# A change to a kernel

A Trainium2 kernel in raw Bass. Each change is traced through the code before it is run; then its result is given, and at the end why.

## The inputs

From the reference program:

~~~python
kernel_name = 'mk_gnn_resnorm_d1_gnn_r32_f2fc92'
~~~

The reference program's inputs, by name, type and shape:

~~~text
x: float32 [3125, 160]
src: int32 [103125]
dst: int32 [103125]
edge_attr_4: float32 [103125, 4]
edge_attr_64: float32 [103125, 64]
node_vec1: float32 [3125, 1]
L0_gnn_lin1_ws: float32 [64, 64]
L0_gnn_lin1_wv: float32 [32, 32]
L0_gnn_fc_w1: float32 [64, 64]
L0_gnn_fc_w2: float32 [64, 224]
L0_gnn_sc_ws: float32 [64, 96]
L0_gnn_sc_wv: float32 [32, 32]
L0_gnn_lin2_ws: float32 [96, 96]
L0_gnn_lin2_wv: float32 [128, 32]
~~~

## The kernel

This version passes the check below.

~~~python
import math
import numpy as np
import concourse.bass as bass
from concourse import mybir
from concourse.alu_op_type import AluOpType as ALU
F32 = mybir.dt.float32
I32 = mybir.dt.int32
ACT = mybir.ActivationFunctionType
AX = mybir.AxisListType
P = 128
S_CH, V_CH = 64, 32
FEAT = S_CH + 3 * V_CH
HID = 64
W_COLS = 2 * S_CH + 3 * V_CH
O_S = 96
O_ALL = O_S + 3 * V_CH
COMP = 4
WINDOW = 32
PROD = 2 * S_CH + 9 * V_CH
TILES = 7
UNIT = TILES * P
STEPS = [(0, 1), (2, 3), (4, 5), (6,)]
GROUPS = [(ab, ts) for ts in STEPS for ab in (0, 1)]
NG = len(GROUPS)
ORDER = [(ab, t) for ab, ts in GROUPS for t in ts]
SLOTS = len(ORDER)
FIRST = [sum(len(ts) for _, ts in GROUPS[:g]) for g in range(NG)]
HALF = FIRST[4]
HALF_COLS = 4 * P
C_W1 = 0
C_W2 = C_W1 + P
C_L1S = C_W2 + W_COLS
C_L1V = C_L1S + S_CH
C_SCS = C_L1V + 3 * V_CH
C_SCV = C_SCS + O_S
C_A = C_SCV + 3 * V_CH
C_V = C_A + P
C_C = C_V + 3 * O_ALL
W_PACK = C_C + V_CH
CROSS = [(0, 2, -1, 1), (1, 0, -1, 2), (1, 2, 1, 0), (2, 0, 1, 1), (0, 1, 1, 2), (2, 1, -1, 0)]
def build(nc, xs_d, xv_d, x_d, src_d, dst_tiles_d, dst_units_d, attr_d, edges_d, node_d, weights_d, out_d, n_nodes):
    node_tiles = math.ceil((n_nodes + 1) / P)
    NN = node_tiles * P
    n_units = dst_units_d.shape[0]
    pairs = n_units // 2
    last_base = NN - WINDOW
    last_rows = n_nodes - (node_tiles - 1) * P
    max_passes = math.ceil((n_nodes + 1) / WINDOW)
    assert n_nodes <= last_base and 0 < last_rows <= P
    sb = lambda name, shape, dt=F32: nc.alloc_sbuf_tensor(name, shape, dt)
    sem = nc.alloc_semaphore
    weights = sb("weights", [P, W_PACK])
    cross_neg = sb("cross_neg", [3 * V_CH, V_CH])
    node_attr = sb("node_attr", [P, node_tiles])
    attr = sb("attr", [P, pairs * SLOTS * COMP])
    rel = sb("rel", [P, pairs * SLOTS])
    dst_tiles = sb("dst_tiles", [P, pairs * SLOTS], I32)
    dst_units = sb("dst_units", [n_units, UNIT], I32)
    edges = sb("edges", [P, UNIT])
    index = [sb("index0", [P, HALF], I32), sb("index1", [P, SLOTS - HALF], I32)]
    ident = sb("ident", [P, P])
    ones = sb("ones", [P, P])
    iota = sb("iota", [P, WINDOW])
    window_step = sb("window_step", [P, 1])
    sums_a = sb("sums_a", [P, 3 * NN])
    sums_v = sb("sums_v", [3 * V_CH, 6 * NN])
    lo = sb("lo", [n_units, 1])
    hi = sb("hi", [n_units, 1])
    span = sb("span", [n_units, 1], I32)
    span_windows = sb("span_windows", [n_units, 1], I32)
    passes = sb("passes", [n_units, 1])
    diag = sb("diag", [n_units, 2 * n_units])
    unit_rows = sb("unit_rows", [P, 2 * n_units])
    pair_passes = sb("pair_passes", [P, pairs])
    total = sb("total", [P, 1])
    base_i = sb("base_i", [P, n_units], I32)
    passes_i = sb("passes_i", [P, pairs + 1], I32)
    ARENA = 2 * NN + node_tiles * FEAT
    arena = sb("arena", [P, ARENA])
    xs = arena[0:S_CH, 0:NN]
    xv = arena[0:3 * V_CH, NN:2 * NN]
    h_all = arena[:, 2 * NN:].rearrange("p (i c) -> p i c", c=FEAT)
    at = [0]
    def cut(n):
        at[0] += n
        assert at[0] <= ARENA
        return arena[:, at[0] - n:at[0]]
    products = cut(4 * 2 * PROD).rearrange("p (g t c) -> p g t c", g=4, t=2)
    selector = cut(SLOTS * P)
    gathered = cut(SLOTS * FEAT).rearrange("p (j c) -> p j c", c=FEAT)
    sums_sb = cut(2 * PROD).rearrange("p (u c) -> p u c", u=2)
    hidden = cut(UNIT)
    onehot = cut(HALF * WINDOW)
    y_all = h_all
    small = sb("small", [P, 2 * O_S + 2 * FEAT + 2 * 6])
    gate_sb = small[:, 0:2 * O_S].rearrange("p (s c) -> p s c", s=2)
    stage_y = small[:, 2 * O_S:2 * O_S + 2 * FEAT].rearrange("p (s c) -> p s c", s=2)
    bn = small[:, 2 * O_S + 2 * FEAT:].rearrange("p (s c) -> p s c", s=2)
    moments = sb("moments", [P, node_tiles * 2])
    rstd = sb("rstd", [P, node_tiles])
    banks = [nc.alloc_psum_tensor(f"bank{i}", [P, 512], F32) for i in range(8)]
    w_ps = banks[0:4]
    sums_ps = banks[4:6]
    turned_ps = banks[6]
    hidden_ps = banks[7]
    turned = turned_ps[:, :]
    table = nc.dram_tensor("h_table", [NN, FEAT], F32, kind="Internal").ap()
    s_weights = sem("weights_loaded")
    s_nodes = sem("node_attr_loaded")
    s_x = [sem(f"x_loaded{i}") for i in range(2)]
    s_dstu = sem("dst_units_loaded")
    s_dstt = sem("dst_tiles_loaded")
    s_attr = sem("attr_loaded")
    s_const = sem("constants_made")
    s_const_step = sem("constant_steps")
    s_lin1 = sem("lin1_scaled")
    s_out_w = sem("output_weights_scaled")
    s_h_mm = sem("h_multiplied")
    s_h_sb = sem("h_scaled")
    s_table = sem("table_stored")
    s_diag = sem("unit_diagonals_made")
    s_rows = sem("unit_rows_multiplied")
    s_ctl = sem("loop_counts_ready")
    s_chain = sem("vector_step_done")
    s_rel = sem("window_moved")
    s_edges = sem("edges_loaded")
    s_index = [sem("index0_loaded"), sem("index1_loaded")]
    s_gather = [sem(f"tile{j}_gathered") for j in range(SLOTS)]
    s_slot = sem("gather_slots_free")
    s_hid_mm = sem("hidden_multiplied")
    s_hid = sem("hidden_ready")
    s_w = sem("mlp_weights_ready")
    s_prod = sem("products_ready")
    s_onehot = sem("onehot_ready")
    s_sel = sem("selector_ready")
    s_agg = sem("group_summed")
    s_copied = [sem("sums_a_copied"), sem("sums_b_copied")]
    s_turned = sem("sums_transposed")
    s_added = sem("sums_added")
    s_zeroed = sem("accumulators_zeroed")
    s_xr = sem("x_rows_loaded")
    s_fin = sem("output_multiplied")
    s_gate = sem("gate_ready")
    s_yv = sem("residual_ready")
    s_mom = sem("moments_ready")
    s_std = sem("std_ready")
    s_norm = sem("rows_normalised")
    s_out = sem("output_stored")
    def w_of(rows, col, n):
        return weights[rows[0]:rows[1], col:col + n]
    def passes_of(eng, v):
        return eng.value_load(passes_i[0:1, bass.ds(v, 1)], min_val=1, max_val=max_passes)
    def counted(eng, reg):
        return eng.snap(reg, min_val=0, max_val=pairs * max_passes)
    X_SPLIT = (0, 13 * P, NN)
    with nc.Block() as block:
        @block.sync
        def _(sp):
            sp.dma_start(weights[:, :], weights_d).then_inc(s_weights, 16)
            sp.dma_start(dst_units[:, :], dst_units_d).then_inc(s_dstu, 16)
            for k in range(2):
                a, b = X_SPLIT[k:k + 2]
                sp.dma_start(xs[:, a:b], xs_d[:, a:b]).then_inc(s_x[k], 16)
                sp.dma_start(xv[:, a:b], xv_d[:, a:b]).then_inc(s_x[k], 16)
            sp.dma_start(attr[:, :], attr_d).then_inc(s_attr, 16)
            for a, b in ((0, 9), (9, 17), (17, node_tiles)):
                sp.wait_ge(s_h_sb, b)
                sp.dma_start(table[a * P:b * P, :].rearrange("(i p) c -> p i c", p=P),
                             h_all[:, a:b, :]).then_inc(s_table, 16)
            sp.wait_ge(s_ctl, 1)
            with sp.register("sync_iteration") as reg:
                sp.reg_mov(reg, 0)
                with sp.Fori(0, pairs) as v:
                    n = passes_of(sp, v)
                    with sp.Fori(0, n):
                        it = counted(sp, reg)
                        sp.wait_ge(s_hid_mm, it * 2)
                        sp.dma_start(edges[:, :], edges_d[bass.ds(v, 1), :, :].rearrange("a p n -> (a p) n"))\
                          .then_inc(s_edges, 16)
                        for half, (a, b) in enumerate(((0, HALF), (HALF, SLOTS))):
                            for j in range(a, b):
                                sp.wait_ge(s_gather[j], it * 16)
                            sp.dma_start(index[half][:, :],
                                         src_d[bass.ds(v, 1), :, a:b].rearrange("a p n -> (a p) n"))\
                              .then_inc(s_index[half], 16)
                        sp.reg_add(reg, reg, 1)
                it = counted(sp, reg)
                sp.wait_ge(s_hid_mm, it * 2)
                sp.dma_start(edges[:, :], edges_d[pairs - 1, :, :]).then_inc(s_edges, 16)
                sp.wait_ge(s_added, it * 2 + 2)
                sp.dma_start(xs, xs_d).then_inc(s_x[0], 16)
                sp.dma_start(xv, xv_d).then_inc(s_x[1], 16)
            full = node_tiles - 1
            sp.dma_start(y_all[:, 0:full, :], x_d[0:full * P, :].rearrange("(i p) c -> p i c", p=P))\
              .then_inc(s_xr, 16)
            sp.dma_start(y_all[0:last_rows, full, :], x_d[full * P:n_nodes, :]).then_inc(s_xr, 16)
            for a, b in ((0, 8), (8, 16), (16, full)):
                sp.wait_ge(s_norm, b)
                sp.dma_start(out_d[a * P:b * P, :].rearrange("(i p) c -> p i c", p=P), y_all[:, a:b, :])\
                  .then_inc(s_out, 16)
            sp.wait_ge(s_norm, node_tiles)
            sp.dma_start(out_d[full * P:n_nodes, :], y_all[0:last_rows, full, :]).then_inc(s_out, 16)
            sp.wait_ge(s_out, 4 * 16)
        @block.gpsimd
        def _(pool):
            pool.memset(ones[:, :], 1.0).then_inc(s_const, 1)
            pool.memset(ident[:, :], 0.0).then_inc(s_const_step, 1)
            pool.wait_ge(s_const_step, 1)
            pool.affine_select(out=ident[:, :], in_=ident[:, :], compare_op=ALU.not_equal, fill=1.0, base=0,
                               pattern=[[-1, P]], channel_multiplier=1).then_inc(s_const, 1)
            pool.iota(iota[:, :], pattern=[[1, WINDOW]], base=0, channel_multiplier=0,
                      allow_small_or_imprecise_dtypes=True).then_inc(s_const, 1)
            pool.memset(sums_v[:, :], 0.0).then_inc(s_zeroed, 1)
            pool.wait_ge(s_table, 3 * 16)
            pool.wait_ge(s_ctl, 1)
            with pool.register("pool_iteration") as reg:
                pool.reg_mov(reg, 0)
                with pool.Fori(0, pairs) as v:
                    n = passes_of(pool, v)
                    with pool.Fori(0, n):
                        it = counted(pool, reg)
                        for g, (ab, ts) in enumerate(GROUPS):
                            if g % 4 == 0:
                                pool.wait_ge(s_index[g // 4], it * 16 + 16)
                            pool.wait_ge(s_prod, it * NG + (g + 1))
                            pool.sem_inc(s_slot, 1)
                            for j in range(FIRST[g], FIRST[g] + len(ts)):
                                col = j - (g // 4) * HALF
                                pool.wait_ge(s_table, 3 * 16)
                                pool.indirect_dma_start(
                                    out=gathered[:, j, :], out_offset=None, in_=table,
                                    in_offset=bass.IndirectOffsetOnAxis(ap=index[g // 4][:, col:col + 1], axis=0))\
                                    .then_inc(s_gather[j], 16)
                        pool.reg_add(reg, reg, 1)
        @block.scalar
        def _(act):
            act.dma_start(node_attr[:, :], node_d).then_inc(s_nodes, 16)
            act.dma_start(dst_tiles[:, :], dst_tiles_d).then_inc(s_dstt, 16)
            act.wait_ge(s_nodes, 16)
            for i in range(node_tiles):
                act.wait_ge(s_h_mm, i + 1)
                nc.scalar.activation(h_all[:, i, :], w_ps[i % 4][:, 0:FEAT], ACT.Copy, scale=node_attr[:, i:i + 1])\
                  .then_inc(s_h_sb, 1)
            def silu(k, half, first):
                a, b = ((0, HALF_COLS), (HALF_COLS, UNIT))[half]
                act.wait_ge(s_hid_mm, k * 2 + (half + 1))
                if not first:
                    act.wait_ge(s_w, (k - 1) * NG + 4 * (half + 1))
                nc.scalar.activation(hidden[:, a:b], hidden_ps[:, 0:b - a], ACT.Silu, scale=1 / math.sqrt(HID))\
                  .then_inc(s_hid, 1)
            act.wait_ge(s_table, 3 * 16)
            silu(0, 0, True)
            silu(0, 1, True)
            act.wait_ge(s_ctl, 1)
            n_it = act.value_load(passes_i[0:1, pairs:pairs + 1], min_val=pairs, max_val=pairs * max_passes)
            with act.Fori(0, n_it) as it:
                silu(it + 1, 0, False)
                silu(it + 1, 1, False)
                for u in (0, 1):
                    act.wait_ge(s_agg, it * NG + (2 * NG - 1 + u))
                    act.wait_ge(s_turned, it * 2 + (u + 1))
                    nc.scalar.activation(sums_sb[:, u, :], sums_ps[u][:, 0:PROD], ACT.Copy)\
                      .then_inc(s_copied[u], 1)
            for i in range(node_tiles):
                rows = last_rows if i == node_tiles - 1 else P
                act.wait_ge(s_fin, i + 1)
                if i >= 2:
                    act.wait_ge(s_yv, i - 1)
                nc.scalar.activation(gate_sb[0:rows, i % 2, :], w_ps[i % 4][0:rows, 0:O_S], ACT.Sigmoid,
                                     scale=node_attr[0:rows, i:i + 1]).then_inc(s_gate, 1)
            act.wait_ge(s_mom, node_tiles + 1)
            nc.scalar.activation(rstd[:, :], rstd[:, :], ACT.Sqrt).then_inc(s_std, 1)
        @block.vector
        def _(dve):
            chain = [0]
            def link(ins):
                chain[0] += 1
                ins.then_inc(s_chain, 1)
                dve.wait_ge(s_chain, chain[0])
            def scale(rows, col, n, by):
                w = w_of(rows, col, n)
                return nc.vector.tensor_scalar(w, w, by, None, ALU.mult)
            dve.sem_inc(s_prod, NG)
            dve.wait_ge(s_weights, 16)
            scale((0, S_CH), C_L1S, S_CH, 1 / math.sqrt(S_CH))
            scale((0, 3 * V_CH), C_L1V, 3 * V_CH, 1 / math.sqrt(V_CH)).then_inc(s_lin1, 1)
            dve.wait_ge(s_dstu, 16)
            nc.vector.tensor_reduce(lo[:, :], dst_units[:, :], AX.X, ALU.min)
            link(nc.vector.tensor_reduce(hi[:, :], dst_units[:, :], AX.X, ALU.max))
            link(nc.vector.tensor_tensor(span[:, :], hi[:, :], lo[:, :], ALU.subtract))
            link(nc.vector.tensor_scalar(span_windows[:, :], span[:, :], int(math.log2(WINDOW)), None,
                                         ALU.logical_shift_right))
            link(nc.vector.tensor_scalar(passes[:, :], span_windows[:, :], 1.0, None, ALU.add))
            dve.wait_ge(s_const, 3)
            eye = ident[0:n_units, 0:n_units]
            nc.vector.tensor_scalar(diag[:, 0:n_units], eye, lo[:, 0:1], None, ALU.mult)
            nc.vector.tensor_scalar(diag[:, n_units:], eye, passes[:, 0:1], None, ALU.mult).then_inc(s_diag, 1)
            dve.wait_ge(s_rows, 1)
            link(nc.vector.tensor_copy(unit_rows[:, :], hidden_ps[:, 0:2 * n_units]))
            by_pair = unit_rows[:, n_units:].rearrange("p (v u) -> p v u", u=2)
            link(nc.vector.tensor_tensor(pair_passes[:, :], by_pair[:, :, 0], by_pair[:, :, 1], ALU.max))
            link(nc.vector.tensor_reduce(total[:, :], pair_passes[:, :], AX.X, ALU.add))
            nc.vector.tensor_copy(base_i[:, :], unit_rows[:, 0:n_units])
            nc.vector.tensor_copy(passes_i[:, 0:pairs], pair_passes[:, :])
            link(nc.vector.tensor_copy(passes_i[:, pairs:], total[:, :]))
            dve.sem_inc(s_ctl, 1)
            dve.wait_ge(s_dstt, 16)
            rel_v = rel[:, :].rearrange("p (v j) -> p v j", j=SLOTS)
            dst_v = dst_tiles[:, :].rearrange("p (v j) -> p v j", j=SLOTS)
            starts = unit_rows[:, 0:n_units].rearrange("p (v u) -> p v u", u=2)
            for u in (0, 1):
                quads = slice(0, 12)
                r = rel_v[:, :, quads].rearrange("p v (q u t) -> p v q u t", u=2, t=2)[:, :, :, u, :]
                d = dst_v[:, :, quads].rearrange("p v (q u t) -> p v q u t", u=2, t=2)[:, :, :, u, :]
                m = starts[:, :, u:u + 1].rearrange("p v (a b) -> p v a b", b=1).to_broadcast([P, pairs, 3, 2])
                nc.vector.tensor_tensor(r, d, m, ALU.subtract)
            link(nc.vector.tensor_tensor(rel_v[:, :, 12:14], dst_v[:, :, 12:14], starts, ALU.subtract))
            dve.sem_inc(s_rel, 1)
            c = 1 / math.sqrt(HID) / math.sqrt(16.0)
            scale((0, S_CH), C_SCS, O_S, 1 / math.sqrt(S_CH))
            scale((0, 3 * V_CH), C_SCV, 3 * V_CH, 1 / math.sqrt(V_CH))
            scale((0, S_CH), C_A, P, c / math.sqrt(96.0))
            scale((S_CH, P), C_A, P, c / math.sqrt(128.0))
            scale((0, V_CH), C_V, 3 * O_ALL, c / math.sqrt(128.0))
            scale((V_CH, 2 * V_CH), C_V, 3 * O_ALL, c / math.sqrt(96.0) / math.sqrt(3.0))
            rows = (2 * V_CH, 3 * V_CH)
            c3 = c / math.sqrt(128.0) / math.sqrt(2.0)
            for s in range(3):
                scale(rows, C_V + s * O_ALL, O_ALL, CROSS[s][2] * c3)
            nc.vector.tensor_scalar(cross_neg[:, :], w_of((0, 3 * V_CH), C_C, V_CH), -c3, None, ALU.mult)
            link(nc.vector.memset(window_step[:, :], float(WINDOW)))
            scale(rows, C_C, V_CH, c3).then_inc(s_out_w, 1)
            nc.vector.memset(sums_a[:, :], 0.0).then_inc(s_zeroed, 1)
            dve.wait_ge(s_table, 3 * 16)
            nc.vector.memset(sums_sb[:, 0, :], 0.0).then_inc(s_copied[0], 1)
            nc.vector.memset(sums_sb[:, 1, :], 0.0).then_inc(s_copied[1], 1)
            dve.wait_ge(s_attr, 16)
            dve.wait_ge(s_zeroed, 2)
            def multiply(it, g):
                ab, ts = GROUPS[g]
                n, j0 = len(ts), FIRST[g]
                w = w_ps[g % 4]
                dve.wait_ge(s_w, it * NG + (g + 1))
                dve.wait_ge(s_agg, it * NG + (g + 5))
                for k in range(n):
                    dve.wait_ge(s_gather[j0 + k], it * 16 + 16)
                wv = w[:, 0:n * W_COLS].rearrange("p (t c) -> p t c", t=n)
                es = gathered[:, j0:j0 + n, 0:S_CH].rearrange("p t (a c) -> p t a c", a=1)\
                    .to_broadcast([P, n, 2, S_CH])
                nc.vector.tensor_tensor(
                    products[:, g % 4, 0:n, 0:2 * S_CH].rearrange("p t (a c) -> p t a c", a=2),
                    wv[:, :, 0:2 * S_CH].rearrange("p t (a c) -> p t a c", a=2), es, ALU.mult)
                for k in range(n):
                    kinds = wv[:, k, 2 * S_CH:].rearrange("p (i a c) -> p i a c", i=1, a=3)\
                        .to_broadcast([P, 3, 3, V_CH])
                    ev = gathered[:, j0 + k, S_CH:].rearrange("p (i a c) -> p i a c", i=3, a=1)\
                        .to_broadcast([P, 3, 3, V_CH])
                    last = nc.vector.tensor_tensor(
                        products[:, g % 4, k, 2 * S_CH:].rearrange("p (i a c) -> p i a c", i=3, a=3),
                        kinds, ev, ALU.mult)
                last.then_inc(s_prod, 1)
            def select(it, v, half):
                a, b = ((0, HALF), (HALF, SLOTS))[half]
                n = b - a
                hot = onehot[:, 0:n * WINDOW].rearrange("p (j n) -> p j n", n=WINDOW)
                r = rel[:, bass.ds(v * SLOTS + a, n)].rearrange("p (j n) -> p j n", n=1).to_broadcast([P, n, WINDOW])
                io = iota[:, :].rearrange("p (j n) -> p j n", j=1).to_broadcast([P, n, WINDOW])
                dve.wait_ge(s_rel, it + 1)
                nc.vector.tensor_tensor(hot, io, r, ALU.is_equal).then_inc(s_onehot, 1)
                dve.wait_ge(s_onehot, it * 2 + (half + 1))
                dve.wait_ge(s_agg, it * NG + 4 * (half + 1))
                e = attr[:, bass.ds((v * SLOTS + a) * COMP, n * COMP)].rearrange("p (j k n) -> p j k n", k=COMP, n=1)\
                    .to_broadcast([P, n, COMP, WINDOW])
                nc.vector.tensor_tensor(
                    selector[:, a * P:b * P].rearrange("p (j k n) -> p j k n", k=COMP, n=WINDOW),
                    hot.rearrange("p j (k n) -> p j k n", k=1).to_broadcast([P, n, COMP, WINDOW]), e, ALU.mult)\
                    .then_inc(s_sel, 1)
            def add_sums(it, u, base):
                dve.wait_ge(s_turned, it * 2 + (u + 1))
                dve.wait_ge(s_added, it * 2 + u)
                def add(tensor, r0, r1, s0, n_sets, off, stride):
                    ps = bass.AP(turned_ps, r0 * 512 + off, [[512, r1 - r0], [stride, n_sets], [1, WINDOW]])
                    acc = tensor[r0:r1, s0 * NN:(s0 + n_sets) * NN].rearrange("p (s n) -> p s n", n=NN)\
                        [:, :, bass.ds(base, WINDOW)]
                    return nc.vector.tensor_tensor(acc, ps, acc, ALU.add)
                add(sums_a, 0, S_CH, 0, 1, 0, P)
                add(sums_a, S_CH, P, 0, 3, WINDOW, WINDOW)
                add(sums_v, 0, V_CH, 0, 3, P, P)
                add(sums_v, V_CH, 2 * V_CH, 0, 3, P + WINDOW, P + WINDOW)
                add(sums_v, 2 * V_CH, 3 * V_CH, 0, 4, P + 3 * WINDOW, 2 * WINDOW)
                add(sums_v, 2 * V_CH, 3 * V_CH, 4, 2, P + 2 * WINDOW, 2 * P).then_inc(s_added, 1)
            with dve.register("vector_iteration") as reg, dve.register("start_a") as reg_a, \
                    dve.register("start_b") as reg_b, dve.register("before_a") as old_a, \
                    dve.register("before_b") as old_b, dve.register("clamped") as tmp:
                dve.reg_mov(reg, 0)
                dve.reg_mov(old_a, 0)
                dve.reg_mov(old_b, 0)
                at_node = lambda r: dve.snap(r, min_val=0, max_val=last_base)
                with dve.Fori(0, pairs) as v:
                    n = passes_of(dve, v)
                    dve.reg_mov(reg_a, dve.value_load(base_i[0:1, bass.ds(v * 2, 1)], min_val=0, max_val=n_nodes))
                    dve.reg_mov(reg_b, dve.value_load(base_i[0:1, bass.ds(v * 2 + 1, 1)], min_val=0,
                                                      max_val=n_nodes))
                    with dve.Fori(0, n):
                        it = counted(dve, reg)
                        multiply(it, 0)
                        select(it, v, 0)
                        multiply(it, 1)
                        add_sums(it, 0, at_node(old_a))
                        multiply(it, 2)
                        multiply(it, 3)
                        select(it, v, 1)
                        r = rel[:, bass.ds(v * SLOTS, SLOTS)]
                        nc.vector.tensor_scalar(r, r, -float(WINDOW), None, ALU.add).then_inc(s_rel, 1)
                        multiply(it, 4)
                        add_sums(it, 1, at_node(old_b))
                        multiply(it, 5)
                        multiply(it, 6)
                        multiply(it, 7)
                        for start, old in ((reg_a, old_a), (reg_b, old_b)):
                            dve.reg_alu(old, start, last_base, ALU.min)
                            dve.reg_add(start, start, WINDOW)
                        dve.reg_add(reg, reg, 1)
                it = counted(dve, reg)
                add_sums(it, 0, at_node(old_a))
                add_sums(it, 1, at_node(old_b))
            dve.wait_ge(s_xr, 32)
            for i in range(node_tiles):
                rows = last_rows if i == node_tiles - 1 else P
                a = node_attr[0:rows, i:i + 1]
                o = w_ps[i % 4]
                gate = gate_sb[0:rows, i % 2, :]
                t = stage_y[0:rows, i % 2, :]
                dve.wait_ge(s_gate, i + 1)
                nc.vector.scalar_tensor_tensor(out=t[:, 0:S_CH], in0=o[0:rows, 0:S_CH], scalar=a,
                                               in1=gate[:, 0:S_CH], op0=ALU.mult, op1=ALU.mult)
                link(nc.vector.scalar_tensor_tensor(
                    out=t[:, S_CH:].rearrange("p (d k) -> p k d", k=3),
                    in0=o[0:rows, O_S:O_ALL].rearrange("p (k d) -> p k d", k=3), scalar=a,
                    in1=gate[:, S_CH:].rearrange("p (k d) -> p k d", k=1).to_broadcast([rows, 3, V_CH]),
                    op0=ALU.mult, op1=ALU.mult))
                y = y_all[0:rows, i, :]
                nc.vector.tensor_tensor(y, y, t, ALU.add).then_inc(s_yv, 1)
                dve.wait_ge(s_yv, i + 1)
                link(nc.vector.bn_stats(bn[0:rows, i % 2, :], y))
                nc.vector.bn_aggr(moments[0:rows, 2 * i:2 * i + 2], bn[0:rows, i % 2, :]).then_inc(s_mom, 1)
            dve.wait_ge(s_mom, node_tiles)
            full = node_tiles - 1
            variance = moments[:, :].rearrange("p (i m) -> p i m", m=2)[:, :, 1]
            link(nc.vector.memset(rstd[:, :], 1.0))
            nc.vector.tensor_scalar(rstd[:, 0:full], variance[:, 0:full], 1e-5, None, ALU.add)
            nc.vector.tensor_scalar(rstd[0:last_rows, full:], variance[0:last_rows, full:], 1e-5, None, ALU.add)\
              .then_inc(s_mom, 1)
            dve.wait_ge(s_std, 1)
            link(nc.vector.reciprocal(rstd[:, :], rstd[:, :]))
            for i in range(node_tiles):
                rows = last_rows if i == node_tiles - 1 else P
                y = y_all[0:rows, i, :]
                nc.vector.tensor_scalar(y, y, moments[0:rows, 2 * i:2 * i + 1], rstd[0:rows, i:i + 1],
                                        ALU.subtract, ALU.mult).then_inc(s_norm, 1)
        @block.tensor
        def _(pe):
            pe.sem_inc(s_agg, NG)
            pe.wait_ge(s_lin1, 1)
            for i in range(node_tiles):
                n0 = i * P
                if n0 in X_SPLIT:
                    pe.wait_ge(s_x[X_SPLIT.index(n0)], 32)
                if i >= 4:
                    pe.wait_ge(s_h_sb, i - 3)
                o = w_ps[i % 4]
                nc.tensor.matmul(o[:, 0:S_CH], xs[:, n0:n0 + P], w_of((0, S_CH), C_L1S, S_CH), start=True, stop=True)
                nc.tensor.matmul(o[:, S_CH:FEAT], xv[:, n0:n0 + P], w_of((0, 3 * V_CH), C_L1V, 3 * V_CH),
                                 start=True, stop=True).then_inc(s_h_mm, 1)
            pe.wait_ge(s_diag, 1)
            nc.tensor.matmul(hidden_ps[:, 0:2 * n_units], ones[0:n_units, :], diag[:, :], start=True, stop=True)\
              .then_inc(s_rows, 1)
            def hidden_half(k, half):
                a, b = ((0, HALF_COLS), (HALF_COLS, UNIT))[half]
                if half == 0:
                    pe.wait_ge(s_edges, k * 16 + 16)
                pe.wait_ge(s_hid, k * 2 + half)
                nc.tensor.matmul(hidden_ps[:, 0:b - a], w_of((0, P), C_W1, P), edges[:, a:b], start=True, stop=True)\
                  .then_inc(s_hid_mm, 1)
            def mlp(it, g):
                ab, ts = GROUPS[g]
                r0 = ab * HID
                pe.wait_ge(s_hid, it * 2 + (1 + g // 4))
                pe.wait_ge(s_prod, it * NG + (g + 5))
                for k, t in enumerate(ts):
                    last = nc.tensor.matmul(w_ps[g % 4][:, k * W_COLS:(k + 1) * W_COLS],
                                            hidden[r0:r0 + HID, t * P:(t + 1) * P],
                                            w_of((r0, r0 + HID), C_W2, W_COLS), start=True, stop=True)
                last.then_inc(s_w, 1)
            def sum_group(it, g):
                ab, ts = GROUPS[g]
                if g % 4 == 0:
                    pe.wait_ge(s_sel, it * 2 + (1 + g // 4))
                if g < 2:
                    pe.wait_ge(s_copied[ab], it + 1)
                pe.wait_ge(s_prod, it * NG + (NG + g + 1))
                for k, t in enumerate(ts):
                    j = FIRST[g] + k
                    last = nc.tensor.matmul(sums_ps[ab][:, 0:PROD], selector[:, j * P:(j + 1) * P],
                                            products[:, g % 4, k, :], start=(t == 0), stop=(t == TILES - 1))
                last.then_inc(s_agg, 1)
            def turn(it, u):
                pe.wait_ge(s_copied[u], it + 1)
                pe.wait_ge(s_added, it * 2 + u)
                nc.tensor.transpose(turned[:, 0:P], sums_sb[:, u, 0:2 * S_CH], ident[:, :])
                for i in range(3):
                    c0 = 2 * S_CH + i * 3 * V_CH
                    last = nc.tensor.transpose(turned[0:3 * V_CH, (i + 1) * P:(i + 2) * P],
                                               sums_sb[:, u, c0:c0 + 3 * V_CH], ident[:, :])
                last.then_inc(s_turned, 1)
            pe.wait_ge(s_ctl, 1)
            hidden_half(0, 0)
            hidden_half(0, 1)
            mlp(0, 0)
            mlp(0, 1)
            n_it = pe.value_load(passes_i[0:1, pairs:pairs + 1], min_val=pairs, max_val=pairs * max_passes)
            with pe.Fori(0, n_it) as it:
                mlp(it, 2)
                mlp(it, 3)
                sum_group(it, 0)
                sum_group(it, 1)
                turn(it, 0)
                mlp(it, 4)
                mlp(it, 5)
                sum_group(it, 2)
                sum_group(it, 3)
                turn(it, 1)
                mlp(it, 6)
                mlp(it, 7)
                hidden_half(it + 1, 0)
                sum_group(it, 4)
                hidden_half(it + 1, 1)
                sum_group(it, 5)
                mlp(it + 1, 0)
                mlp(it + 1, 1)
                sum_group(it, 6)
                sum_group(it, 7)
            turn(n_it, 0)
            turn(n_it, 1)
            pe.wait_ge(s_added, n_it * 2 + 2)
            pe.wait_ge(s_out_w, 1)
            pe.wait_ge(s_x[0], 48)
            pe.wait_ge(s_x[1], 48)
            for i in range(node_tiles):
                if i >= 4:
                    pe.wait_ge(s_yv, i - 3)
                o = w_ps[i % 4]
                n0 = i * P
                terms = [(xs[:, n0:n0 + P], w_of((0, S_CH), C_SCS, O_S), 0),
                         (xv[:, n0:n0 + P], w_of((0, 3 * V_CH), C_SCV, 3 * V_CH), O_S),
                         (sums_a[:, n0:n0 + P], w_of((0, P), C_A, P), 0)]
                for s in (1, 2):
                    terms.append((sums_a[:, s * NN + n0:s * NN + n0 + P], w_of((0, P), C_A + O_S, V_CH),
                                  O_S + s * V_CH))
                for s in range(3):
                    terms.append((sums_v[:, s * NN + n0:s * NN + n0 + P],
                                  w_of((0, 3 * V_CH), C_V + s * O_ALL, O_ALL), 0))
                for s in range(3, 6):
                    _, _, sign, k = CROSS[s]
                    terms.append((sums_v[:, s * NN + n0:s * NN + n0 + P],
                                  w_of((0, 3 * V_CH), C_C, V_CH) if sign > 0 else cross_neg[:, :], O_S + k * V_CH))
                for n, (lhs, rhs, col) in enumerate(terms):
                    last = nc.tensor.matmul(o[:, col:col + rhs.shape[1]], lhs, rhs, start=(n == 0),
                                            stop=(n == len(terms) - 1), skip_group_check=True)
                last.then_inc(s_fin, 1)
def kernel(x, src, dst, edge_attr_4, edge_attr_64, node_vec1, L0_gnn_lin1_ws, L0_gnn_lin1_wv, L0_gnn_fc_w1,
           L0_gnn_fc_w2, L0_gnn_sc_ws, L0_gnn_sc_wv, L0_gnn_lin2_ws, L0_gnn_lin2_wv):
    import concourse.bacc as bacc
    from concourse.bass_utils import run_bass_kernel_spmd
    arr = lambda a: np.ascontiguousarray(a)
    x, src, dst, e4, e64, a = map(arr, (x, src, dst, edge_attr_4, edge_attr_64, node_vec1))
    w1, w2 = arr(L0_gnn_fc_w1), arr(L0_gnn_fc_w2)
    l1s, l1v, scs, scv = map(arr, (L0_gnn_lin1_ws, L0_gnn_lin1_wv, L0_gnn_sc_ws, L0_gnn_sc_wv))
    l2s, l2v = map(arr, (L0_gnn_lin2_ws, L0_gnn_lin2_wv))
    n, e = x.shape[0], src.shape[0]
    tiles = math.ceil((n + 1) / P)
    NN = tiles * P
    pairs = math.ceil(e / (2 * UNIT))
    e_pad = pairs * 2 * UNIT
    def padded(v, fill=0):
        out = np.full((e_pad,) + v.shape[1:], fill, v.dtype)
        out[:e] = v
        return out
    def by_tile(v):
        v = v.reshape((pairs, 2, TILES, P) + v.shape[1:])
        v = np.stack([v[:, ab, t] for ab, t in ORDER], axis=1)
        return np.ascontiguousarray(np.swapaxes(v, 1, 2))
    src_t = by_tile(padded(src))
    dst_p = padded(dst, n)
    dst_t = np.ascontiguousarray(by_tile(dst_p).transpose(1, 0, 2)).reshape(P, pairs * SLOTS)
    attr_t = np.ascontiguousarray(by_tile(padded(e4)).transpose(1, 0, 2, 3)).reshape(P, pairs * SLOTS * COMP)
    edges = np.ascontiguousarray(padded(e64).reshape(pairs, 2, UNIT, HID).transpose(0, 1, 3, 2))\
        .reshape(pairs, 2 * HID, UNIT)
    xs = np.zeros((S_CH, NN), x.dtype)
    xs[:, :n] = x[:, :S_CH].T
    xv = np.zeros((3 * V_CH, NN), x.dtype)
    xv[:, :n] = x[:, S_CH:].reshape(n, V_CH, 3).transpose(2, 1, 0).reshape(3 * V_CH, n)
    node = np.zeros((NN,), a.dtype)
    node[:n] = a[:, 0]
    node = np.ascontiguousarray(node.reshape(tiles, P).T)
    w = np.zeros((P, W_PACK), w1.dtype)
    for u in (0, 1):
        w[u * HID:(u + 1) * HID, C_W1 + u * HID:C_W1 + (u + 1) * HID] = w1
        w[u * HID:(u + 1) * HID, C_W2:C_W2 + W_COLS] = w2
    w[:S_CH, C_L1S:C_L1S + S_CH] = l1s
    w[:S_CH, C_SCS:C_SCS + O_S] = scs
    w[:S_CH, C_A:C_A + O_S] = l2s[:S_CH]
    w[S_CH:, C_A + O_S:C_A + P] = l2v[:S_CH]
    for i in range(3):
        rows = slice(i * V_CH, (i + 1) * V_CH)
        w[rows, C_L1V + i * V_CH:C_L1V + (i + 1) * V_CH] = l1v
        w[rows, C_SCV + i * V_CH:C_SCV + (i + 1) * V_CH] = scv
        c = C_V + i * O_ALL
        w[0:V_CH, c + O_S + i * V_CH:c + O_S + (i + 1) * V_CH] = l2v[S_CH:S_CH + V_CH]
        w[V_CH:2 * V_CH, c:c + O_S] = l2s[S_CH:]
        k = CROSS[i][3]
        w[2 * V_CH:3 * V_CH, c + O_S + k * V_CH:c + O_S + (k + 1) * V_CH] = l2v[S_CH + V_CH:]
    w[2 * V_CH:3 * V_CH, C_C:] = l2v[S_CH + V_CH:]
    arrays = {"xs": xs, "xv": xv, "x": x, "src": src_t, "dst_tiles": dst_t,
              "dst_units": dst_p.reshape(pairs * 2, UNIT), "attr": attr_t, "edges": edges, "node": node, "weights": w}
    nc = bacc.Bacc("TRN2", target_bir_lowering=False, num_devices=1)
    args = [nc.dram_tensor(f"{k}_dram", v.shape, mybir.dt.from_np(v.dtype), kind="ExternalInput").ap()
            for k, v in arrays.items()]
    out = nc.dram_tensor("out_dram", x.shape, F32, kind="ExternalOutput").ap()
    build(nc, *args, out, n)
    r = run_bass_kernel_spmd(nc, [{f"{k}_dram": v for k, v in arrays.items()}], core_ids=[0])
    return r.results[0]["out_dram"]
~~~

## The check

Each version is built for the chip and then run in the instruction-level simulator with its race detector on. The run must end, and the outputs must be finite and agree with the reference within bounds. A version can fail by a data race, a semaphore race, a deadlock, NaN or inf, wrong values, a read of memory that it has not written, or a refusal by the build. The simulator fills memory that was never written with NaN and refuses most reads of bytes that still belong to an earlier tile.

## Change 1, to the kernel above

~~~diff
--- before.py
+++ after.py
@@ -25,6 +25,7 @@
 ORDER = [(ab, t) for ab, ts in GROUPS for t in ts]
 SLOTS = len(ORDER)
 FIRST = [sum(len(ts) for _, ts in GROUPS[:g]) for g in range(NG)]
+INDEX_COLS = [(FIRST[2 * q], FIRST[2 * q + 1] + len(STEPS[q])) for q in range(len(STEPS))]
 HALF = FIRST[4]
 HALF_COLS = 4 * P
 C_W1 = 0
@@ -57,7 +58,7 @@
     dst_tiles = sb("dst_tiles", [P, pairs * SLOTS], I32)
     dst_units = sb("dst_units", [n_units, UNIT], I32)
     edges = sb("edges", [P, UNIT])
-    index = [sb("index0", [P, HALF], I32), sb("index1", [P, SLOTS - HALF], I32)]
+    index = [sb(f"index{q}", [P, b - a], I32) for q, (a, b) in enumerate(INDEX_COLS)]
     ident = sb("ident", [P, P])
     ones = sb("ones", [P, P])
     iota = sb("iota", [P, WINDOW])
@@ -124,7 +125,7 @@
     s_chain = sem("vector_step_done")
     s_rel = sem("window_moved")
     s_edges = sem("edges_loaded")
-    s_index = [sem("index0_loaded"), sem("index1_loaded")]
+    s_index = [sem(f"index{q}_loaded") for q in range(len(INDEX_COLS))]
     s_gather = [sem(f"tile{j}_gathered") for j in range(SLOTS)]
     s_slot = sem("gather_slots_free")
     s_hid_mm = sem("hidden_multiplied")
@@ -174,20 +175,19 @@
                     n = passes_of(sp, v)
                     with sp.Fori(0, n):
                         it = counted(sp, reg)
-                        sp.wait_ge(s_hid_mm, it * 2)
+                        sp.wait_ge(s_hid_mm, it * 2 + 2)
                         sp.dma_start(edges[:, :], edges_d[bass.ds(v, 1), :, :].rearrange("a p n -> (a p) n"))\
                           .then_inc(s_edges, 16)
-                        for half, (a, b) in enumerate(((0, HALF), (HALF, SLOTS))):
-                            for j in range(a, b):
-                                sp.wait_ge(s_gather[j], it * 16)
-                            sp.dma_start(index[half][:, :],
+                        for q, (a, b) in enumerate(INDEX_COLS):
+                            sp.wait_ge(s_prod, it * NG + 2 * (q + 1))
+                            sp.dma_start(index[q][:, :],
                                          src_d[bass.ds(v, 1), :, a:b].rearrange("a p n -> (a p) n"))\
-                              .then_inc(s_index[half], 16)
+                              .then_inc(s_index[q], 16)
                         sp.reg_add(reg, reg, 1)
                 it = counted(sp, reg)
-                sp.wait_ge(s_hid_mm, it * 2)
+                sp.wait_ge(s_hid_mm, it * 2 + 2)
                 sp.dma_start(edges[:, :], edges_d[pairs - 1, :, :]).then_inc(s_edges, 16)
-                sp.wait_ge(s_added, it * 2 + 2)
+                sp.wait_ge(s_added, it * 2 + 4)
                 sp.dma_start(xs, xs_d).then_inc(s_x[0], 16)
                 sp.dma_start(xv, xv_d).then_inc(s_x[1], 16)
             full = node_tiles - 1
@@ -211,7 +211,6 @@
             pool.iota(iota[:, :], pattern=[[1, WINDOW]], base=0, channel_multiplier=0,
                       allow_small_or_imprecise_dtypes=True).then_inc(s_const, 1)
             pool.memset(sums_v[:, :], 0.0).then_inc(s_zeroed, 1)
-            pool.wait_ge(s_table, 3 * 16)
             pool.wait_ge(s_ctl, 1)
             with pool.register("pool_iteration") as reg:
                 pool.reg_mov(reg, 0)
@@ -220,16 +219,16 @@
                     with pool.Fori(0, n):
                         it = counted(pool, reg)
                         for g, (ab, ts) in enumerate(GROUPS):
-                            if g % 4 == 0:
-                                pool.wait_ge(s_index[g // 4], it * 16 + 16)
+                            if g % 2 == 0:
+                                pool.wait_ge(s_index[g // 2], it * 16 + 16)
                             pool.wait_ge(s_prod, it * NG + (g + 1))
                             pool.sem_inc(s_slot, 1)
                             for j in range(FIRST[g], FIRST[g] + len(ts)):
-                                col = j - (g // 4) * HALF
+                                col = j - INDEX_COLS[g // 2][0]
                                 pool.wait_ge(s_table, 3 * 16)
                                 pool.indirect_dma_start(
                                     out=gathered[:, j, :], out_offset=None, in_=table,
-                                    in_offset=bass.IndirectOffsetOnAxis(ap=index[g // 4][:, col:col + 1], axis=0))\
+                                    in_offset=bass.IndirectOffsetOnAxis(ap=index[g // 2][:, col:col + 1], axis=0))\
                                     .then_inc(s_gather[j], 16)
                         pool.reg_add(reg, reg, 1)
         @block.scalar
@@ -243,7 +242,7 @@
                   .then_inc(s_h_sb, 1)
             def silu(k, half, first):
                 a, b = ((0, HALF_COLS), (HALF_COLS, UNIT))[half]
-                act.wait_ge(s_hid_mm, k * 2 + (half + 1))
+                act.wait_ge(s_hid_mm, k * 2 + (half + 3))
                 if not first:
                     act.wait_ge(s_w, (k - 1) * NG + 4 * (half + 1))
                 nc.scalar.activation(hidden[:, a:b], hidden_ps[:, 0:b - a], ACT.Silu, scale=1 / math.sqrt(HID))\
@@ -281,6 +280,7 @@
                 w = w_of(rows, col, n)
                 return nc.vector.tensor_scalar(w, w, by, None, ALU.mult)
             dve.sem_inc(s_prod, NG)
+            dve.sem_inc(s_added, 2)
             dve.wait_ge(s_weights, 16)
             scale((0, S_CH), C_L1S, S_CH, 1 / math.sqrt(S_CH))
             scale((0, 3 * V_CH), C_L1V, 3 * V_CH, 1 / math.sqrt(V_CH)).then_inc(s_lin1, 1)
@@ -377,7 +377,7 @@
                     .then_inc(s_sel, 1)
             def add_sums(it, u, base):
                 dve.wait_ge(s_turned, it * 2 + (u + 1))
-                dve.wait_ge(s_added, it * 2 + u)
+                dve.wait_ge(s_added, it * 2 + (u + 2))
                 def add(tensor, r0, r1, s0, n_sets, off, stride):
                     ps = bass.AP(turned_ps, r0 * 512 + off, [[512, r1 - r0], [stride, n_sets], [1, WINDOW]])
                     acc = tensor[r0:r1, s0 * NN:(s0 + n_sets) * NN].rearrange("p (s n) -> p s n", n=NN)\
@@ -461,6 +461,7 @@
         @block.tensor
         def _(pe):
             pe.sem_inc(s_agg, NG)
+            pe.sem_inc(s_hid_mm, 2)
             pe.wait_ge(s_lin1, 1)
             for i in range(node_tiles):
                 n0 = i * P
@@ -475,11 +476,12 @@
             pe.wait_ge(s_diag, 1)
             nc.tensor.matmul(hidden_ps[:, 0:2 * n_units], ones[0:n_units, :], diag[:, :], start=True, stop=True)\
               .then_inc(s_rows, 1)
-            def hidden_half(k, half):
+            def hidden_half(k, half, first=False):
                 a, b = ((0, HALF_COLS), (HALF_COLS, UNIT))[half]
                 if half == 0:
                     pe.wait_ge(s_edges, k * 16 + 16)
-                pe.wait_ge(s_hid, k * 2 + half)
+                if half or not first:
+                    pe.wait_ge(s_hid, k * 2 + half)
                 nc.tensor.matmul(hidden_ps[:, 0:b - a], w_of((0, P), C_W1, P), edges[:, a:b], start=True, stop=True)\
                   .then_inc(s_hid_mm, 1)
             def mlp(it, g):
@@ -506,7 +508,7 @@
                 last.then_inc(s_agg, 1)
             def turn(it, u):
                 pe.wait_ge(s_copied[u], it + 1)
-                pe.wait_ge(s_added, it * 2 + u)
+                pe.wait_ge(s_added, it * 2 + (u + 2))
                 nc.tensor.transpose(turned[:, 0:P], sums_sb[:, u, 0:2 * S_CH], ident[:, :])
                 for i in range(3):
                     c0 = 2 * S_CH + i * 3 * V_CH
@@ -514,8 +516,8 @@
                                                sums_sb[:, u, c0:c0 + 3 * V_CH], ident[:, :])
                 last.then_inc(s_turned, 1)
             pe.wait_ge(s_ctl, 1)
-            hidden_half(0, 0)
-            hidden_half(0, 1)
+            hidden_half(0, 0, True)
+            hidden_half(0, 1, True)
             mlp(0, 0)
             mlp(0, 1)
             n_it = pe.value_load(passes_i[0:1, pairs:pairs + 1], min_val=pairs, max_val=pairs * max_passes)
@@ -542,7 +544,7 @@
                 sum_group(it, 7)
             turn(n_it, 0)
             turn(n_it, 1)
-            pe.wait_ge(s_added, n_it * 2 + 2)
+            pe.wait_ge(s_added, n_it * 2 + 4)
             pe.wait_ge(s_out_w, 1)
             pe.wait_ge(s_x[0], 48)
             pe.wait_ge(s_x[1], 48)
~~~

### Trace

1. Hunks in order.
 - `INDEX_COLS`: new column ranges.
 - `index`: four SBUF tensors in place of two.
 - `s_index`: four semaphores.
 - SP loop: `s_hid_mm` threshold +2, the `s_gather` waits replaced by `s_prod` waits, four index DMAs per trip.
 - SP tail: `s_hid_mm` +2 and `s_added` +2.
 - Pool: one `s_table` wait dropped; index selection by `g // 2`.
 - ACT `silu`: threshold +2.
 - DVE: `sem_inc(s_added, 2)`; `add_sums` wait +2.
 - PE: `sem_inc(s_hid_mm, 2)`; `hidden_half` gets `first`; `turn` and the final `s_added` wait +2.

2. `INDEX_COLS` by hand. The group lengths are 2,2,2,2,2,2,1,1, so FIRST = 0,2,4,6,8,10,12,13.
 - The ranges are q0 (0, 2+2=4), q1 (4, 6+2=8), q2 (8, 12), q3 (12, 13+1=14). They cover 0..13 once, and SLOTS is 14.
 - The tensors are [128,4] three times and [128,2] once, 14 int32 columns in all; before they were 8+6. The data bytes are the same.
 - The names `index0`..`index3` are distinct. The semaphore names are distinct too, and two more semaphores leave the total near 65, below the 256 on the core that the Trainium skill's overview gives, of which some are reserved.

3. Pool's column: `col = j - INDEX_COLS[g // 2][0]`.
 - For g=0, j=0,1 gives cols 0,1 of index0. For g=1, j=2,3 gives cols 2,3. For g=5, j=10,11 with base 8 gives cols 2,3 of index2. For g=7, j=13 with base 12 gives col 1 of index3, width 2.
 - Each lies inside its tensor and holds the `src_d[..., a:b]` column j, since the DMA copies a:b into columns 0..b-a. Destination and source both have shape [128, b-a].

4. Is index[q] written before the gather reads it? Pool waits `s_index[g // 2]` for `it * 16 + 16` at g=0,2,4,6. The odd group of each pair follows on the same queue and uses the same tensor. One DMA adds 16 per trip: 16 after it=0, 32 after it=1. The full count arrives before either gather of the pair is issued, so the read is covered.

5. Can SP overwrite index[q] while a gather of the previous trip still reads it? This is the heart of the change, because `sp.wait_ge(s_gather[j], it * 16)` is gone.
 - The new wait is `s_prod >= it * NG + 2 * (q + 1)`. `dve.sem_inc(s_prod, NG)` puts 8 there first, and each `multiply` adds 1 on its last product. After multiply(i, g) the value is 8 + 8i + g + 1.
 - it=0: the thresholds are 2,4,6,8, all met by the first 8. Nothing has read index yet.
 - it=1, q=0: 10 is multiply(0,1). q=3: 16 is multiply(0,7). it=5, q=2: 46 = 8+32+6 is multiply(4,5). In general it is multiply(it-1, 2q+1), the second group of that pair.
 - multiply(it-1, g) runs after `dve.wait_ge(s_gather[j0 + k], it * 16 + 16)` taken at it-1, which is the full completion count of that gather. Multiplies 2q and 2q+1 sit in order on the DVE queue, so both groups' gathers have landed. A landed gather has finished reading its offsets.
 - Had the threshold been 2q+1, group 2q+1 would have been open; `2 * (q + 1)` covers both.

6. Do two DMAs share `s_index[q]` in flight? Load it+1 needs multiply(it, 2q+1), which needs gathers that Pool issued after seeing `it*16+16` on that same semaphore. One at a time, so the DMA page's warning about a semaphore shared by two DMAs in flight does not apply. `s_gather[j]` is alike: Pool issues the next gather after `s_prod >= it*NG + g+1`, i.e. multiply(it-1, g), which waited for the previous count.

7. Does the SP order now lock up? In trip it, SP needs hidden_half(it-1,1) for edges, then multiply(it-1, 1), 3, 5, 7.
 - multiply(it-1,7) needs mlp(it-1,7) and s_agg (it-1)*8+12, which is sum_group(it-1,3); both are in PE's loop it-1 before `hidden_half(it, 0)`.
 - It also needs gathers of trip it-1, whose indices SP issued a trip earlier. It does not need any gather of trip it.
 - PE's `hidden_half(it + 1, 0)` in loop it waits edges of it+1, which SP issues after index3 of trip it, i.e. after multiply(it-1,7), already behind. No cycle appears.
 - First trip: edges(0) needs s_hid_mm ≥ 2, given at the head of PE's stream; the index loads need at most 8.

8. The `s_hid_mm` offset. The initial value is 2, and hidden_half(k, half) brings it to 2 + 2k + half + 1.
 - silu waits `k * 2 + (half + 3)`: k=0, half 0 gives 3; k=4, half 1 gives 12 = 2+8+2. Exact.
 - SP at it waits 2it+2, which is hidden_half(it-1,1), the last reader of edges. The tail at it=n_it uses the same form, before the extra edges load for hidden_half(n_it).
 - Every printed wait on this semaphore moved. The increments come from PE only, in its program order.

9. The `s_added` offset. The initial value is 2, and each add_sums adds 1.
 - add_sums(it,u) waits 2it+u+2, exactly the adds before it. turn(it,u) waits the same count, so `turned_ps` is rewritten only after the last add has read it.
 - At it=0 the values are 2 and 3, given by `dve.sem_inc(s_added, 2)` and then one add.
 - At the end there are 2(n_it+1) adds, 2n_it+4 in total. SP and PE both wait for that number, so it is reached and means all adds.
 - A missed site would be one too early by two adds; the users are SP, add_sums, turn and the final PE wait, and all four changed.

10. Skipped wait in `hidden_half(0, 0, True)`: the old threshold was 0, no constraint. Half 1 still waits `s_hid >= 1`, so silu(0,0) has read bank 7. DVE's earlier read of bank 7 into `unit_rows` is closed by `pe.wait_ge(s_ctl, 1)`.

11. Removed Pool `s_table` wait: could a gather write `gathered`, which lies over `h_all`, while the table store reads it? The wait for 48 still stands directly before each `indirect_dma_start`. Between the old place and there Pool does only register operations, loop branches, value loads, waits and `sem_inc(s_slot)`, which nobody waits on.

12. Tail: SP reloads xs and xv into the arena over products, selector and gathered. SP no longer waits on gathers there, but it waits for all adds. Those follow turn, s_copied, s_agg, s_prod and so every multiply and its gathers; a gather DMA left open is not possible.

13. Weighing: every threshold shift matches its initial increment, and the index split stays in bounds. The riskiest new access is the index[q] reload against the earlier gathers, closed by `sp.wait_ge(s_prod, it * NG + 2 * (q + 1))` through multiply's `s_gather` waits. No fault was found, so a pass is expected.

Verdict before the run: it passes the check (chance of passing: 95 in 100).

### Result

The version passed the check.

## Why change 1 passed

A near version failed with a data race:

~~~text
RaceCondition: Single-core race (core 0)
WRITE(index0) without proper synchronization with prior op READ(index0) that updates tile0_gathered to 16, but this WRITE only waited on tile0_gathered >= 0. The current op is SDMA packets on HWDGE queue of SP (qSPDynamicHW) engines 0,1,2,3,4,5,6,7,8,9,10,11,12,13,14,15 (#14 on engine 0).
Prior Instruction I-198 :  PL DMACopy out=[dt.float32@arena_set+5120:[[10400, 128], [1, 160]]] in=[dt.float32@h_table_set:[[160, 3200], [1, 160]], dt.int32@index0_set:[[8, 128], [1, 1]], R[Pool_last_index_196]] queue=qPoolDynamic mode=Copy oob_is_err=True cce_op=AluOpType.bypass single_packet=False ant_dge_precooked=False  update:S[tile0_gathered]+=16
[cut]
~~~

From that version to this one (the hunks that bear on the fault; 2 others are left out):

~~~diff
--- before.py
+++ after.py
@@ -125,6 +126,5 @@
     s_rel = sem("window_moved")
     s_edges = sem("edges_loaded")
-    s_index = [sem("index0_loaded"), sem("index1_loaded")]
-    s_index_read = [sem("index0_read"), sem("index1_read")]
+    s_index = [sem(f"index{q}_loaded") for q in range(len(INDEX_COLS))]
     s_gather = [sem(f"tile{j}_gathered") for j in range(SLOTS)]
     s_slot = sem("gather_slots_free")
@@ -179,9 +179,9 @@
                         sp.dma_start(edges[:, :], edges_d[bass.ds(v, 1), :, :].rearrange("a p n -> (a p) n"))\
                           .then_inc(s_edges, 16)
-                        for half, (a, b) in enumerate(((0, HALF), (HALF, SLOTS))):
-                            sp.wait_ge(s_index_read[half], it + 1)
-                            sp.dma_start(index[half][:, :],
+                        for q, (a, b) in enumerate(INDEX_COLS):
+                            sp.wait_ge(s_prod, it * NG + 2 * (q + 1))
+                            sp.dma_start(index[q][:, :],
                                          src_d[bass.ds(v, 1), :, a:b].rearrange("a p n -> (a p) n"))\
-                              .then_inc(s_index[half], 16)
+                              .then_inc(s_index[q], 16)
                         sp.reg_add(reg, reg, 1)
                 it = counted(sp, reg)
@@ -212,6 +212,4 @@
                       allow_small_or_imprecise_dtypes=True).then_inc(s_const, 1)
             pool.memset(sums_v[:, :], 0.0).then_inc(s_zeroed, 1)
-            pool.sem_inc(s_index_read[0], 1)
-            pool.sem_inc(s_index_read[1], 1)
             pool.wait_ge(s_ctl, 1)
             with pool.register("pool_iteration") as reg:
@@ -222,15 +220,14 @@
                         it = counted(pool, reg)
                         for g, (ab, ts) in enumerate(GROUPS):
-                            if g % 4 == 0:
-                                pool.wait_ge(s_index[g // 4], it * 16 + 16)
+                            if g % 2 == 0:
+                                pool.wait_ge(s_index[g // 2], it * 16 + 16)
                             pool.wait_ge(s_prod, it * NG + (g + 1))
                             pool.sem_inc(s_slot, 1)
                             for j in range(FIRST[g], FIRST[g] + len(ts)):
-                                col = j - (g // 4) * HALF
+                                col = j - INDEX_COLS[g // 2][0]
                                 pool.wait_ge(s_table, 3 * 16)
                                 pool.indirect_dma_start(
                                     out=gathered[:, j, :], out_offset=None, in_=table,
-                                    in_offset=bass.IndirectOffsetOnAxis(ap=index[g // 4][:, col:col + 1], axis=0),
-                                    engine_sem=s_index_read[g // 4] if j in (HALF - 1, SLOTS - 1) else None)\
+                                    in_offset=bass.IndirectOffsetOnAxis(ap=index[g // 2][:, col:col + 1], axis=0))\
                                     .then_inc(s_gather[j], 16)
                         pool.reg_add(reg, reg, 1)
~~~

The delicate place is SP reloading `index[q]` while a gather of the previous trip may still read it. It holds through `sp.wait_ge(s_prod, it * NG + 2 * (q + 1))`. After the initial 8, that count is reached only by multiply(it-1, 2q+1); for it=1, q=0 it is 10. Each multiply first takes `dve.wait_ge(s_gather[j0 + k], it * 16 + 16)`, and DVE runs groups 2q and 2q+1 in order, so the wait covers every gather that used the tensor.

The near version waited on `s_index_read[half]`, raised through `engine_sem=` on the gathers with j equal to `HALF - 1` and `SLOTS - 1`. The message names the pair: SP's write of index0 against gather I-198, which updates tile0_gathered to 16, while the write "only waited on tile0_gathered >= 0". So the checker did not take that semaphore as ordering the gather's completion. When `engine_sem` fires is not printed.

The deciding rule comes from the message and from the Trainium skill's DMA page: only the full completion count shows that a DMA has landed. The passing kernel before the change waited `s_gather[j]` at `it * 16` for each j directly; now the same fact reaches SP through DVE. A pass in the simulator is not a chip run.

The trace in hindsight. The forecast was right. Step 5 decided it: recounted, 10, 16 and 46 are multiply(0,1), multiply(0,7) and multiply(4,5), each behind full gather counts. Step 2 is false in one number: "leave the total near 65"; the printed `sem` calls make 59, which does not alter the conclusion. Steps 8 and 9 recount correctly: silu at k=4, half 1 waits 12, and both final `s_added` waits reach 2n_it+4. The result settles for the checker that the indirect path from gather through DVE to SP counts as ordering, and that four index loads per trip do not lock up. Step 12's "no longer" is loose: the printed tail had no `s_gather` wait before the change either, and its conclusion stands. No step rested on left-out lines.

To carry over. When a direct wait on a DMA's completion is replaced by a wait on another engine's semaphore, check that the increment which meets the new threshold comes after that engine's own wait for the full completion count of every DMA that reads the buffer.
